# A change to a kernel

A Trainium2 kernel in raw Bass. Each change is traced through the code before it is run; then its result is given, and at the end why.

## The kernel

This version passes the check below. Parts that the changes do not touch are left out, as marked.

~~~python
from contextlib import ExitStack
import concourse.bass as bass
from concourse import mybir
P = 128
F32 = mybir.dt.float32
I32 = mybir.dt.int32
BF16 = mybir.dt.bfloat16
U32 = mybir.dt.uint32
ALU = mybir.AluOpType
ACT = mybir.ActivationFunctionType
AX = mybir.AxisListType
ONE_TAG = 0x40000000
DST_BITS = 13
# ... lines 14 to 19 stand in the diff
    E = src.shape[0]
    H, D, _ = W_heads.shape
    HD = H * D
    HID = W1.shape[1]
    NE = Wg.shape[1]
    NT = -(-N // P)
    LASTP = N - (NT - 1) * P
    KF = C // P
    KH = HD // P
    HR = HD + H
    HR2 = C + 4
    MC = HID // P
    EP = 125
    EC = E // EP
    SC = 1024
    PC = SC - EC
    FB = SC.bit_length() - 1
    GT = 2
    UG = 8
    NG = -(-((E + NT * (GT * P - 1)) // (GT * P)) // UG) * UG
    NTL = NG * GT
    US = UG * GT
    HV = H - 3
    SURPLUS = ((NT * P + P - 1) << DST_BITS) | PAD_DST | ONE_TAG
    assert EP * EC == E and P * PC >= NT * (GT * P - 1) and NTL <= SC and N <= NT * P < PAD_DST
# ... lines 45 to 47 left out
    BT = 4
    NB1 = -(-NT // BT)
    NB2 = -(-((N + NE * (P - 1)) // P) // BT)
    TT = NB2 * BT
    T_SURPLUS = (NE << DST_BITS) | PAD_DST | ONE_TAG
    assert P * TPC >= NE * (P - 1) and TT <= TC and NB2 % 2 == 0 and NB1 % 2 == 1
    XR = 2 * C + 2
    with ExitStack() as ctx:
        def sb(name, shape, dt=F32):
            return ctx.enter_context(nc.sbuf_tensor(name, shape, dt))
        def ps(name, shape, dt=F32):
            return ctx.enter_context(nc.psum_tensor(name, shape, dt))
        def sem(name):
            return ctx.enter_context(nc.semaphore(name))
        h1_dram = nc.dram_tensor("h1_rows", (NT * P, HR), F32, kind="Internal").ap()
        h2_dram = nc.dram_tensor("h2_rows", (NT * P, HR2), F32, kind="Internal").ap()
        tok_dram = nc.dram_tensor("token_rows", (NT * P, XR), F32, kind="Internal").ap()
        order_dram = nc.dram_tensor("token_order", (P * TC,), F32, kind="Internal").ap()
        WD0 = (NT + 1) * C
        arena = sb("arena", [P, max((NT + 1) * HD, WD0 + NE * MC * C)])
        xn = arena[:, 0:NT * C].rearrange("p (t f) -> p t f", t=NT)
        wraw = arena[:, NT * C:NT * C + KH * C].rearrange("p (c f) -> p c f", c=KH)
        wo0 = NT * C + KH * C
        woraw = arena[:, wo0:wo0 + KF * HD].rearrange("p (m f) -> p m f", m=KF)
        wd_sb = arena[:, WD0:WD0 + NE * MC * C]
        work = sb("work", [P, US * HR])
# ... lines 74 to 80 stand in the diff
        padwini = work[:, 3 * EC + 3 * PC:3 * EC + 4 * PC].bitcast(I32)
        def ring(n, width, depth=2):
# ... lines 83 to 102 stand in the diff
        iota = sb("iota", [P, P])
        iotai = work[:, 3 * EC + 4 * PC:3 * EC + 4 * PC + P].bitcast(I32)
        ones = sb("ones", [P, P])
        wT = sb("wT", [P, KF, HD + 2 * H])
        amat = sb("amat", [P, KH, 2 * H])
# ... lines 108 to 113 stand in the diff
        gcol = sb("gcol", [P, KH])
        becol = sb("becol", [P, KH])
        goutb, beoutb = wT[:, 0, 0:C], wT[:, 1, 0:C]
        stats = sb("stats", [P, NT, 6])
        mean = sb("mean", [P, NT])
        var = sb("var", [P, NT])
        rstd = sb("rstd", [P, NT])
        tmp = sb("tmp", [P, NT])
        xnT = work[:, 8 * HD:9 * HD].rearrange("p (s k q) -> p s k q", s=2, k=KF)
        hrow = ring(11 * HD, HR)
        hraw = ring(11 * HD + 2 * HR, HR)
        bias1 = work[:, 9 * HD:9 * HD + HR]
        bias_s = sb("bias_s", [P, H])
        s_tab = sb("s_tab", [P, (NT + 1) * H])
        s_tab2 = sb("s_tab2", [P, NT + 1])
        keys = [sb("keys_a", [P, SC]), sb("keys_b", [P, SC])]
        var1, rstd1 = (keys[0][:, n * NT * H:(n + 1) * NT * H] for n in range(2))
        mean1, tmp1 = (keys[1][:, n * NT * H:(n + 1) * NT * H] for n in range(2))
        xT = [k[:, :].rearrange("p (k q) -> p k q", k=KF) for k in keys]
        cnt = sb("cnt", [P, NT])
        tot = sb("tot", [P, NT + 1])
        toti = sb("toti", [P, NT], I32)
        padf = sb("padf", [P, NT])
        padcum = sb("padcum", [P, NT])
        zeros = sb("zeros", [P, NT])
        sgn = sb("sgn", [P, 1])
        sgni = sb("sgni", [P, 1], I32)
        dst_idx = sb("dst_idx", [P, NTL], I32)
        src_lo = sb("src_lo", [P, NTL])
        win_i = sb("win_i", [P, NG], I32)
        win_pe = sb("win_pe", [P, NG // 4], I32)
        win_dve = sb("win_dve", [P, NG // 4], I32)
        staged = sb("staged", [P, 2, US // 2], I32)
# ... lines 147 to 149 left out
        s_rest = keys[0][:, 0:2 * (NT + 1) * H].rearrange("p (a n) -> p a n", a=2)
# ... lines 151 to 153 left out
        scaled = sb("scaled", [P, 2 * GT * HD])
        scaled1 = scaled[:, :].rearrange("p (s u f) -> p s u f", s=2, u=GT)
        scaled2 = scaled[:, 0:2 * GT * P].rearrange("p (s u f) -> p s u f", s=2, u=GT)
        w1_sb = scaled[:, :].rearrange("p (k f) -> p k f", k=KF)
        assert 2 * GT * HD == KF * HID
        b1c = sb("b1c", [P, MC])
        wg_sb = sb("wg_sb", [P, MC, NE])
        bg_sb = sb("bg_sb", [NE, 1])
# ... lines 162 to 167 stand in the diff
        picki = sb("picki", [P, NT], I32)
        tpadno = sb("tpadno", [P, TPC], I32)
        tpadnof = sb("tpadnof", [P, TPC])
# ... lines 171 to 176 stand in the diff
        st_from = sb("st_from", [P, 2, BT], I32)
        st_to = sb("st_to", [P, 2, BT], I32)
        orow = arena[:, 0:2 * BT * C].rearrange("p (s c) -> p s c", s=2 * BT)
        bd_sb = arena[0:1, 2 * BT * C:(2 * BT + NE) * C]
        big = ps("big", [P, 4, 512])
        tps = ps("tps", [P, 2, 512])
# ... lines 183 to 193 left out
        class Agg:
            def __init__(self, n):
                self.staged = sem(f"idx_staged{n}")
                self.got = [sem(f"got{n}_{c}") for c in range(US)]
# ... lines 198 to 206 left out
                self.mm = sem(f"agg_mm{n}")
                self.added = sem(f"added{n}")
        agg = [Agg(1), Agg(2)]
        sums, centred = sem("sums"), sem("centred")
        x1_scaled, x1t_mm, elu_act, elu_u, h2_mm, h2_ready = (sem("x1_scaled"), sem("x1t_mm"), sem("elu_act"),
# ... lines 212 to 218 stand in the diff
        xn2_ready, xn2T_mm, xn2T_ready = sem("xn2_ready"), sem("xn2T_mm"), sem("xn2T_ready")
        up_mm, up_ready, lg_mm, lg_ready = sem("up_mm"), sem("up_ready"), sem("lg_mm"), sem("lg_ready")
        tok_stored = [sem("tok_stored0"), sem("tok_stored1")]
        lexp_asked, lexp_done, prob_ready, prob_stored = (sem("lexp_asked"), sem("lexp_done"), sem("prob_ready"),
                                                          sem("prob_stored"))
# ... lines 224 to 227 left out
        xt2_mm, xt2_ready, up2_mm, up2_ready = sem("xt2_mm"), sem("xt2_ready"), sem("up2_mm"), sem("up2_ready")
        y_mm, o_ready, sto_done, out_done = sem("y_mm"), sem("o_ready"), sem("sto_done"), sem("out_done")
        def wait(eng, s, n):
            if not (isinstance(n, int) and n <= 0):
                eng.wait_ge(s, n)
        def pool_wait(s, n):
# ... lines 234 to 239 stand in the diff
            step(0, 0)
            step(1, 1)
            m = n // 2
            with eng.Fori(1, m) as i:
                step(2 * i, 0)
                step(2 * i + 1, 1)
            for t in range(2 * m, n + extra):
                step(t, t % 2)
# ... lines 248 to 255 left out
        def cols(t, width):
            return bass.ds(t * width, width)
# ... lines 258 to 275 left out
        br2_ready, y_batch, bd_in = sem("br2_ready"), sem("y_batch"), sem("bd_in")
# ... lines 277 to 290 left out
        def _(sp):
            sp.dma_start(srcdst[0:EP, 0, :], src.rearrange("(p c) -> p c", p=EP)).then_inc(edges_in, 16)
            sp.dma_start(srcdst[0:EP, 1, :], dst.rearrange("(p c) -> p c", p=EP)).then_inc(edges_in, 16)
            sp.wait_ge(zero_x, 2)
            sp.dma_start(xn[:, 0:NT - 1, :], x[0:(NT - 1) * P, :].rearrange("(t p) f -> p t f", p=P)).then_inc(x_in, 16)
            sp.dma_start(xn[0:LASTP, NT - 1, :], x[(NT - 1) * P:N, :]).then_inc(x_in, 16)
            sp.dma_start(wraw, W_heads.rearrange("h d f -> (h d) f").rearrange("(c p) f -> p c f", p=P)).then_inc(w_in, 16)
            sp.dma_start(woraw, W_out.rearrange("(m p) f -> p m f", p=P)).then_inc(w_in, 16)
            def column(to, v):
                sp.dma_start(to, v.rearrange("(c p) -> p c", p=P), allow_slow_non_contiguous=True).then_inc(w_in, 16)
# ... lines 301 to 315 left out
            def store1(t, j):
                wait(sp, biased, t + 1)
                sp.dma_start(h1_dram[cols(t, P), :], hrow[:, j, :]).then_inc(h_stored[j], 16)
            steps(sp, NT, 0, store1)
            for to, vec in ((goutb, g_out), (beoutb, beta_out)):
                sp.dma_start(to, vec.rearrange("(o n) -> o n", o=1).broadcast_to([P, C])).then_inc(gb_in, 16)
            def store2(t, j):
                wait(sp, h2_ready, t + 1)
                sp.dma_start(h2_dram[cols(t, P), :], hrow[:, j, 0:HR2]).then_inc(h2_stored[j], 16)
            steps(sp, NT, 0, store2)
            sp.wait_ge(h2_mm, NT)
            for e in range(NE):
                sp.dma_start(wd_sb[:, e * MC * C:(e + 1) * MC * C].rearrange("p (c f) -> p c f", c=MC),
# ... lines 329 to 353 stand in the diff
            sp.wait_ge(order_out, 16)
            sp.dma_start(tord[:, :].bitcast(F32), order_dram.rearrange("(c p) -> p c", p=P),
                         allow_slow_non_contiguous=True).then_inc(order_in, 16)
            sp.wait_ge(out_done, 16 * TT)
        @block.gpsimd
        def _(pool):
# ... lines 360 to 366 left out
            pool.iota(padno, pattern=[[1, PC]], base=0, channel_multiplier=PC).then_inc(consts, 1)
# ... lines 368 to 371 left out
            pool.memset(s_tab[:, NT * H:(NT + 1) * H], 0.0).then_inc(consts, 1)
            pool.memset(s_tab2[:, NT:NT + 1], 0.0).then_inc(consts, 1)
            pool.memset(hrow[:, :, :], 0.0).then_inc(consts, 1)
            def add_bias(t, j):
                pool_wait(h_ready, t + 1)
                if isinstance(t, int):
# ... lines 378 to 380 left out
                pool.tensor_tensor(hrow[:, j, 0:HR], hraw[:, j, :], bias1[:, 0:HR], ALU.add).then_inc(biased, 1)
            pool.wait_ge(bias_ready, 1)
            steps(pool, NT, 0, add_bias)
            def gathers(a, table, rows, width, used):
                def turn(i):
                    for half in range(2):
                        lo = half * (US // 2)
                        first = UG * i + half * (UG // 2)
                        pool_wait(used, first - UG // 2)
                        pool.tensor_copy(staged[:, half, :], dst_idx[:, bass.ds(US * i + lo, US // 2)]).then_inc(a.staged, 1)
                        pool_wait(a.staged, 2 * i + half + 1)
                        for c in range(lo, lo + US // 2):
                            pool.indirect_dma_start(rows[:, c, 0:width], None, table[:, :],
                                                    bass.IndirectOffsetOnAxis(ap=staged[:, half, c - lo:c - lo + 1].bitcast(U32),
# ... lines 395 to 400 left out
            pool.wait_ge(h_stored[1], 16 * (NT // 2))
            gathers(agg[0], h1_dram, got1, HR, agg[0].mm)
            pool.wait_ge(h2_stored[0], 16 * ((NT + 1) // 2))
            pool.wait_ge(h2_stored[1], 16 * (NT // 2))
            gathers(agg[1], h2_dram, got2, HR2, agg[1].mm)
# ... lines 406 to 413 stand in the diff
                    pool_wait(o_ready, BT * (b - 1))
                    pool.tensor_copy(st_from[:, j, :], tok_from[:, bass.ds(BT * b, BT)]).then_inc(st_done, 1)
                    pool_wait(st_done, b + 1)
                    for q in range(BT):
                        c = BT * j + q
                        pool.indirect_dma_start(tok[:, c, :], None, tok_dram[:, :],
                                                bass.IndirectOffsetOnAxis(ap=st_from[:, j, q:q + 1].bitcast(U32), axis=0)
                                                ).then_inc(tok_in[c], 16)
                if is_in(b - 1, NB2):
                    k = 1 - j
                    pool_wait(out_done, 16 * BT * (b - 1))
                    pool.tensor_copy(st_to[:, k, :], tok_to[:, bass.ds(BT * (b - 1), BT)]).then_inc(sto_done, 1)
                    pool_wait(sto_done, b)
                    for q in range(BT):
                        pool_wait(o_ready, BT * (b - 1) + q + 1)
                        pool_wait(out_done, 16 * (BT * (b - 1) + q))
                        pool.indirect_dma_start(out[:, :], bass.IndirectOffsetOnAxis(ap=st_to[:, k, q:q + 1].bitcast(U32), axis=0),
                                                orow[:, BT * k + q, :], None, bounds_check=N - 1, oob_is_err=False
                                                ).then_inc(out_done, 16)
            steps(pool, NB2, 1, tokens)
        @block.vector
        def _(v):
            def done(ins):
                chain[0] += 1
                return ins.then_inc(dve, 1)
            def settle():
                v.wait_ge(dve, chain[0])
            asked = [0]
            def inverse_root(var_, y, t_):
# ... lines 443 to 450 left out
                done(v.tensor_tensor(t_, y, y, ALU.mult))
                settle()
                done(v.tensor_tensor(t_, t_, var_, ALU.mult))
                settle()
                done(v.tensor_scalar(t_, t_, -0.5, 1.5, ALU.mult, ALU.add))
                settle()
                done(v.tensor_tensor(y, y, t_, ALU.mult))
                settle()
            def finish_stats():
                settle()
                done(v.tensor_tensor(mean[:, :], stats[:, :, 1], stats[:, :, 4], ALU.add))
                done(v.tensor_tensor(tmp[:, :], stats[:, :, 1], stats[:, :, 4], ALU.subtract))
                done(v.tensor_tensor(var[:, :], stats[:, :, 2], stats[:, :, 5], ALU.add))
                settle()
                done(v.tensor_scalar(mean[:, :], mean[:, :], 0.5, None, ALU.mult))
                done(v.tensor_tensor(tmp[:, :], tmp[:, :], tmp[:, :], ALU.mult))
                done(v.tensor_scalar(var[:, :], var[:, :], 1.0 / C, LN_EPS, ALU.mult, ALU.add))
                settle()
                done(v.scalar_tensor_tensor(var[:, :], tmp[:, :], 0.25, var[:, :], ALU.mult, ALU.add))
                inverse_root(var[:, :], rstd[:, :], tmp[:, :])
                v.sem_inc(rstd_done, 1)
            v.wait_ge(edges_in, 32)
            v.wait_ge(consts, 10)
            done(v.memset(zeros[:, :], 0.0))
# ... lines 475 to 489 stand in the diff
            v.wait_ge(x_in, 32)
            for t in range(NT):
                done(v.bn_stats(stats[:, t, :], xn[:, t, :]))
            finish_stats()
            for t in range(NT):
                v.tensor_scalar(xn[:, t, :], xn[:, t, :], mean[:, t:t + 1], rstd[:, t:t + 1],
                                ALU.subtract, ALU.mult).then_inc(xn_ready, 1)
            v.wait_ge(wt_mm, 2 * KH + 2)
            v.tensor_tensor(brow2[:, :], brow2[:, :], big[0:1, 3, 0:C + 2], ALU.subtract).then_inc(br2_ready, 1)
            counted = [0]
            def pad_keys(nw, unit, pno, pnof, pwin, pwini, to, tag, step_, offset):
# ... lines 501 to 505 left out
                done(v.tensor_tensor(padf[:, 0:nw], tot[:, 1:nw + 1], tot[:, 0:nw], ALU.subtract))
                settle()
                done(v.tensor_scalar(toti[:, 0:nw], padf[:, 0:nw], float(unit - 1), None, ALU.add))
                settle()
                sh = unit.bit_length() - 1
                done(v.tensor_scalar(toti[:, 0:nw], toti[:, 0:nw], sh, sh, ALU.logical_shift_right, ALU.logical_shift_left))
                settle()
                done(v.tensor_tensor(padf[:, 0:nw], toti[:, 0:nw], padf[:, 0:nw], ALU.subtract))
# ... lines 514 to 516 left out
                done(v.tensor_tensor_scan(padcum[:, 0:nw], padf[:, 0:nw], zeros[:, 0:nw], 0.0, ALU.add, ALU.add))
                for w in range(nw):
                    settle()
                    done(v.scalar_tensor_tensor(pwin, pnof, padcum[:, w:w + 1], pwin, ALU.is_ge, ALU.add))
                settle()
                done(v.tensor_scalar(pwini, pwin, float(step_), float(offset), ALU.mult, ALU.add))
# ... lines 523 to 624 left out
            def split_scores(tab, nh):
# ... lines 626 to 628 left out
                for k in range(3):
                    to = parts[:, :, k, :]
# ... lines 631 to 642 left out
            def aggregate(a, layer):
                nh, width, got, hr = (H, HD, got1, HR) if layer == 0 else (1, C, got2, HR2)
                windows = Windows(v, win_dve, -1)
                def step(g, j):
# ... lines 647 to 655 left out
                    if is_in(g + 2, NG):
# ... lines 657 to 663 left out
                        v.tensor_tensor(score[:, k % 4, :, 0:nh], big[:, 2 + k % 2, 0:GT * nh].rearrange("p (u h) -> p u h", u=GT),
                                        got[:, GT * k:GT * k + GT, width:width + nh], ALU.add).then_inc(a.score, 1)
                        wait(v, a.score, g + 3)
                        v.scalar_tensor_tensor(lrel[:, k % 4, :, 0:nh], score[:, k % 4, :, 0:nh], LEAK, score[:, k % 4, :, 0:nh],
                                               ALU.mult, ALU.max).then_inc(a.lrel, 1)
                    k = (j + 1) % UG
                    if is_in(g + 1, NG):
                        wait(v, a.exp, g + 2)
                        wait(v, a.mm, g)
                        if layer == 0:
                            for u in range(GT):
                                ins = v.tensor_tensor(
# ... lines 676 to 678 left out
                            ins.then_inc(a.scaled, 1)
                        else:
                            v.tensor_tensor(scaled2[:, k % 2, :, :], hot[:, k, :, :],
                                            ew[:, k % 4, :, 0:1].broadcast_to([P, GT, P]), ALU.mult).then_inc(a.scaled, 1)
                    if is_in(g - 1, NG):
# ... lines 684 to 686 left out
                        to = arena[:, bass.ds(w * width, width)]
                        v.tensor_tensor(to, to, big[:, (j + 1) % 2, 0:width], ALU.add).then_inc(a.added, 1)
# ... lines 689 to 691 left out
            def head_stats(t, j):
                for h in range(H):
                    ins = v.bn_stats(hstats[:, (t * H + h) * 6:(t * H + h + 1) * 6], arena[:, t * HD + h * D:t * HD + (h + 1) * D])
                ins.then_inc(sums, 1)
# ... lines 696 to 700 left out
            done(v.tensor_tensor(tmp1, hs[:, :, 1], hs[:, :, 4], ALU.subtract))
            done(v.tensor_tensor(var1, hs[:, :, 2], hs[:, :, 5], ALU.add))
            settle()
            done(v.tensor_scalar(mean1, mean1, 0.5, None, ALU.mult))
            done(v.tensor_tensor(tmp1, tmp1, tmp1, ALU.mult))
            done(v.tensor_scalar(var1, var1, 1.0 / D, LN_EPS, ALU.mult, ALU.add))
            settle()
            done(v.scalar_tensor_tensor(var1, tmp1, 0.25, var1, ALU.mult, ALU.add))
# ... lines 709 to 711 left out
            def x1_tile(t, j):
                if is_in(t, NT):
                    tile = arena[:, cols(t, HD)].rearrange("p (h d) -> p h d", h=H)
                    v.tensor_tensor(tile, tile, by_head(mean1[:, cols(t, H)]), ALU.subtract).then_inc(centred, 1)
                    wait(v, centred, t + 1)
                    wait(v, x1t_mm, t - 1)
                    v.tensor_tensor(x1s[:, j, :].rearrange("p (h d) -> p h d", h=H), tile, by_head(rstd1[:, cols(t, H)]),
                                    ALU.mult).then_inc(x1_scaled, 1)
                if is_in(t - 1, NT):
                    wait(v, elu_act, t)
                    wait(v, h2_mm, t - 2)
                    v.scalar_tensor_tensor(u1[:, 1 - j, :], ex1[:, 1 - j, :], 1.0, re1[:, 1 - j, :],
                                           ALU.min, ALU.add).then_inc(elu_u, 1)
            steps(v, NT, 1, x1_tile)
            v.wait_ge(x1t_mm, NT)
            done(v.memset(arena[:, 0:(NT + 1) * C], 0.0))
            settle()
            v.wait_ge(s2_ready, NT)
            split_scores(s_tab2[:, :], 1)
            aggregate(agg[1], 1)
            def stat2(t, j):
                v.bn_stats(stats[:, bass.ds(t, 1), :].rearrange("p o s -> p (o s)"), arena[:, cols(t, C)]).then_inc(sum_done, 1)
            steps(v, NT, 0, stat2)
# ... lines 735 to 781 stand in the diff
            done(v.tensor_reduce(lgmax[:, :], lg, AX.X, ALU.max))
            settle()
            done(v.tensor_tensor(lg, lg, each(lgmax[:, :]), ALU.subtract))
            settle()
            v.sem_inc(lexp_asked, 1)
            v.wait_ge(lexp_done, 1)
            done(v.tensor_reduce(prob[:, :], lgx, AX.X, ALU.add))
# ... lines 789 to 794 left out
            done(v.tensor_scalar(lgx, lg, 0.0, float(NE), ALU.is_lt, ALU.mult))
            settle()
            done(v.tensor_tensor(lgx, lgx, eiota[:, :].rearrange("p (o e) -> p o e", o=1).broadcast_to([P, NT, NE]), ALU.add))
            done(v.memset(pick[:, :], float(2 * NE)))
            settle()
            done(v.tensor_reduce(pick[:, 0:NT - 1], lgx[:, 0:NT - 1, :], AX.X, ALU.min))
            done(v.tensor_reduce(pick[0:LASTP, NT - 1:NT], lgx[0:LASTP, NT - 1:NT, :], AX.X, ALU.min))
            settle()
            for e in range(NE):
                done(v.tensor_scalar(tmp[:, :], pick[:, :], float(e), 0.0, ALU.is_le, ALU.add, accum_out=cnt_e[:, e:e + 1]))
                settle()
            v.sem_inc(cnt_ready, 1)
            done(v.memset(tkeys[0][:, 0:TC].bitcast(I32), T_SURPLUS))
# ... lines 808 to 811 left out
            done(v.tensor_tensor(tkeys[0][:, 0:NT - 1].bitcast(I32), picki[:, 0:NT - 1], tokno[:, 0:NT - 1], ALU.bitwise_or))
            done(v.tensor_tensor(tkeys[0][0:LASTP, NT - 1:NT].bitcast(I32), picki[0:LASTP, NT - 1:NT],
                                 tokno[0:LASTP, NT - 1:NT], ALU.bitwise_or))
# ... lines 815 to 828 left out
            def outputs(b, j):
                for q in range(BT):
# ... lines 831 to 834 left out
                    v.scalar_tensor_tensor(orow[:, c, :], keyps[:, q % 2, 0:C], tok[:, c, 2 * C:2 * C + 1], tok[:, c, 0:C],
                                           ALU.mult, ALU.add).then_inc(o_ready, 1)
            steps(v, NB2, 0, outputs)
        @block.scalar
        def _(act):
            act.dma_start(brow[:, 0:HD], b_heads.rearrange("h d -> (h d)").rearrange("(o n) -> o n", o=1)).then_inc(bh_in, 16)
            act.dma_start(brow2[:, 0:C], b_out.rearrange("(o n) -> o n", o=1)).then_inc(bh_in, 16)
            asked = [0]
            def root(y, v_):
                asked[0] += 1
                act.wait_ge(sqrt_asked, asked[0])
                act.activation(y, v_, ACT.Sqrt).then_inc(sqrt_done, 1)
# ... lines 847 to 851 left out
            for c in range(KH):
                act.wait_ge(wt_mm, KH + c + 1)
                act.activation(woT[:, c, 0:C], tps[:, c % 2, 0:C], ACT.Copy).then_inc(wt_ready, 1)
# ... lines 855 to 857 left out
            act.activation(brow[:, HD:HD + 2 * H], big[0:1, 2, 0:2 * H], ACT.Copy).then_inc(wt_ready, 1)
# ... lines 859 to 863 left out
            act.activation(bias1[:, HD:HR], big[:, 1, H:2 * H], ACT.Copy).then_inc(bias_ready, 1)
            act.activation(bias_s[:, :], big[:, 1, 0:H], ACT.Copy).then_inc(wt_ready, 2)
            def rows1(t, j):
# ... lines 867 to 870 left out
                act.activation(s_tab[:, cols(t, H)], big[:, 2 * j + 1, 0:H], ACT.Copy).then_inc(s_ready, 1)
                wait(act, biased, t - 1)
                act.activation(hraw[:, j, 0:HD], big[:, 2 * j, 0:HD], ACT.Copy)
                act.activation(hraw[:, j, HD:HR], big[:, 2 * j + 1, H:2 * H], ACT.Copy).then_inc(h_ready, 1)
            act.wait_ge(consts, 10)
            steps(act, NT, 0, rows1)
            def weights(a, layer):
                nh = H if layer == 0 else 1
                def step(g, j):
# ... lines 880 to 884 left out
                    if is_in(g + 2, NG):
# ... lines 886 to 888 left out
                        act.activation(ew[:, k, :, 0:nh], lrel[:, k, :, 0:nh], ACT.Exp, scale=-1.0).then_inc(a.exp, 1)
                    if layer == 0 and is_in(g + 1, NG):
# ... lines 891 to 893 left out
                        for u in range(GT):
                            for h in range(HV, H):
                                ins = act.activation(scaled1[:, k % 2, u, h * D:(h + 1) * D], got1[:, GT * k + u, h * D:(h + 1) * D],
                                                     ACT.Copy, scale=ew[:, k % 4, u, h:h + 1])
                        ins.then_inc(a.scaled_act, 1)
                group_steps(act, step)
            weights(agg[0], 0)
            root(rstd1, var1)
            def elu1(t, j):
                if is_in(t, NT):
                    wait(act, x1t_mm, t + 1)
                    wait(act, elu_u, t - 1)
                    for c in range(KH):
                        z = tps[:, j, c * P:(c + 1) * P]
                        act.activation(ex1[:, j, c * P:(c + 1) * P], z, ACT.Exp, bias=becol[:, c:c + 1], scale=gcol[:, c:c + 1])
                        ins = act.activation(re1[:, j, c * P:(c + 1) * P], z, ACT.Relu, bias=becol[:, c:c + 1], scale=gcol[:, c:c + 1])
                    ins.then_inc(elu_act, 1)
                if is_in(t - 2, NT):
                    wait(act, h2_mm, t - 1)
                    if isinstance(t, int):
# ... lines 914 to 916 left out
                    act.activation(s_tab2[:, cols(t - 2, 1)], big[:, j, C:C + 1], ACT.Copy).then_inc(s2_ready, 1)
# ... lines 918 to 921 left out
            for t in range(4):
                elu1(t, t % 2)
            with act.Fori(2, NT // 2) as i:
                elu1(2 * i, 0)
                elu1(2 * i + 1, 1)
# ... lines 927 to 960 stand in the diff
            pe.wait_ge(cnt_ready, 1)
            pe.matmul(keyps[:, 0, 0:NT], ones[0:EP, :], cnt[0:EP, :], start=True, stop=True).then_inc(cnt_mm, 1)
            pe.wait_ge(w_in, 16 * (2 + 7 + 2 * H + 2))
            for c in range(2 * KH):
                if c >= 2:
                    pe.wait_ge(wt_ready, c - 1)
                for k in range(KF):
                    raw = wraw[:, c, k * P:(k + 1) * P] if c < KH else woraw[:, k, (c - KH) * P:(c - KH + 1) * P]
                    last = pe.transpose(tps[:, c % 2, k * P:(k + 1) * P], raw, ident[:, :])
                last.then_inc(wt_mm, 1)
            for k in range(KF):
# ... lines 972 to 976 left out
            for c in range(KH):
                for m in range(KF):
                    pe.matmul(big[:, 0, 2 * c:2 * c + 2], woraw[:, m, c * P:(c + 1) * P], a2[:, m, :],
                              start=(m == 0), stop=(m == KF - 1))
            for m in range(KF):
                last = pe.matmul(big[0:1, 3, 0:2], bocol[:, m:m + 1], a2[:, m, :], start=(m == 0), stop=(m == KF - 1))
# ... lines 983 to 985 left out
            for c in range(KH):
                last = pe.matmul(big[0:1, 3, 0:C + 2], ones[:, 0:1], woT[:, c, :], start=(c == 0), stop=(c == KH - 1))
            last.then_inc(wt_mm, 1)
            pe.matmul(big[:, 0, 0:HD], ones[0:1, :], brow[:, 0:HD], start=True, stop=True)
            pe.matmul(big[:, 1, 0:2 * H], ones[0:1, :], brow[:, HD:HD + 2 * H], start=True, stop=True).then_inc(wt_mm, 1)
            def turn_x(t, j):
                wait(pe, xn_ready, t + 1)
                wait(pe, xt_ready, t - 1)
                for k in range(KF):
# ... lines 995 to 1019 left out
            def sums_of(a, layer):
# ... lines 1021 to 1023 left out
                def step(g, j):
# ... lines 1025 to 1032 left out
                    if is_in(g + 3, NG):
# ... lines 1034 to 1037 left out
                        for u in range(GT):
                            for part in range(3):
                                last = pe.matmul(big[:, 2 + k % 2, u * nh:(u + 1) * nh], hotT[:, k % 2, u, :],
                                                 tab[:, bass.ds(w * (3 * nh) + part * nh, nh)], start=(part == 0), stop=(part == 2))
                        last.then_inc(a.src_mm, 1)
                    if is_in(g, NG):
# ... lines 1044 to 1056 left out
            def h2(t, j):
                if is_in(t, NT):
                    wait(pe, x1_scaled, t + 1)
                    wait(pe, elu_act, t - 1)
                    for c in range(KH):
                        last = pe.transpose(tps[:, j, c * P:(c + 1) * P], x1s[:, j, c * P:(c + 1) * P], ident[:, :])
                    last.then_inc(x1t_mm, 1)
                if is_in(t - 1, NT):
                    k = 1 - j
                    wait(pe, elu_u, t)
                    wait(pe, h2_ready, t - 2)
                    for c in range(KH):
                        pe.matmul(big[:, k, 0:C + 2], u1[:, k, c * P:(c + 1) * P], woT[:, c, :], start=(c == 0), stop=False)
# ... lines 1070 to 1077 stand in the diff
                    wait(pe, t_ready, BT * b + q - 1)
                    for k in range(KF):
                        last = pe.transpose(tps[:, q % 2, k * P:(k + 1) * P], src_of(j, q)[:, k * P:(k + 1) * P], ident[:, :])
                    last.then_inc(t_mm, 1)
                wait(pe, t_ready, BT * b + nq)
                for c in range(MC):
                    wait(pe, u_ready, MC * b + c - 3)
                    for k in range(KF):
                        last = pe.matmul(big[:, c % 4, 0:nq * P], w1_sb[:, k, c * P:(c + 1) * P], xT[j][:, k, 0:nq * P],
                                         start=(k == 0), stop=(k == KF - 1))
                    last.then_inc(u_mm, 1)
            pe.wait_ge(w1_in, 16)
            def logit_batch(b, j):
                nq = last1(b)
                up(b, j, nq, lambda j, q: xn2[:, BT * j + q, :], lambda b, j, q: wait(pe, xn2_ready, BT * b + q + 1),
                   xn2T_mm, xn2T_ready, up_mm, up_ready)
                wait(pe, up_ready, MC * (b + 1))
                wait(pe, lgT_ready, b)
                for c in range(MC):
                    last = pe.matmul(keyps[0:NE, 0, 0:nq * P], wg_sb[:, c, :], hT[:, c, 0:nq * P],
                                     start=(c == 0), stop=(c == MC - 1))
                last.then_inc(lg_mm, 1)
            def logit_turn(b, j):
# ... lines 1101 to 1103 left out
                for q in range(last1(b)):
                    last = pe.transpose(keyps[:, 1, q * NE:(q + 1) * NE], lgT[0:NE, q * P:(q + 1) * P], ident[0:NE, 0:NE])
# ... lines 1106 to 1109 left out
            steps(pe, NB1, 0, logit_both)
            pe.wait_ge(cnt_ready, 2)
            pe.matmul(keyps[:, 0, 0:NE], ones[:, :], cnt_e[:, :], start=True, stop=True).then_inc(cnt_mm, 1)
# ... lines 1113 to 1119 left out
            pe.wait_ge(wd_in, 16 * NE)
            pe.wait_ge(order_dec, 1)
            pe.wait_ge(bd_in, 16)
            def expert_batch(b, j):
# ... lines 1124 to 1129 left out
                wait(pe, up2_ready, MC * (b + 1))
# ... lines 1131 to 1140 left out
                pe.sem_inc(y_batch, 1)
# ... lines 1142 to 1163 left out
~~~

## The check

Each version is built for the chip and then run in the instruction-level simulator with its race detector on. The run must end, and the outputs must be finite and agree with the reference within bounds. A version can fail by a data race, a semaphore race, a deadlock, NaN or inf, wrong values, a read of memory that it has not written, or a refusal by the build. The simulator fills memory that was never written with NaN and refuses most reads of bytes that still belong to an earlier tile.

## Change 1, to the kernel above

~~~diff
--- before.py
+++ after.py
@@ -14,6 +14,7 @@
 PAD_DST = (1 << DST_BITS) - 1
 LN_EPS = 1e-5
 LEAK = 0.2
+ROOT_SEED = 0x5f3759df
 def build(nc, x, src, dst, W_heads, b_heads, a_heads, g_heads, beta_heads, W_out, b_out, a_out, g_out, beta_out,
           W1, b1, Wg, bg, Wd, bd, out):
     N, C = x.shape
@@ -74,7 +75,8 @@
         got1 = work[:, :].rearrange("p (s r) -> p s r", s=US)
         got2 = work[:, 0:US * HR2].rearrange("p (s r) -> p s r", s=US)
         srcdst = work[:, 0:2 * EC].bitcast(I32).rearrange("p (a c) -> p a c", a=2)
-        srcf = work[:, 2 * EC:3 * EC]
+        src_win = work[:, 2 * EC:3 * EC]
+        src_winb = work[:, 3 * EC + 4 * PC + P:3 * EC + 4 * PC + P + EC // 2].bitcast(BF16)
         padno = work[:, 3 * EC:3 * EC + PC].bitcast(I32)
         padnof = work[:, 3 * EC + PC:3 * EC + 2 * PC]
         padwin = work[:, 3 * EC + 2 * PC:3 * EC + 3 * PC]
@@ -83,20 +85,14 @@
             return work[:, n:n + depth * width].rearrange("p (s w) -> p s w", s=depth)
         hstats = work[:, 10 * HD:10 * HD + NT * H * 6]
         assert 10 * HD + NT * H * 6 <= US * HR
+        x1s = ring(8 * HD, HD)
         ex1 = ring(2 * HD, HD)
         re1 = ring(4 * HD, HD)
         u1 = ring(6 * HD, HD)
-        x1s = ring(8 * HD, HD)
-        yb = ring(0, C)
-        zb = ring(2 * C, C)
-        ex2 = ring(4 * C, C)
-        re2 = ring(6 * C, C)
-        u2 = ring(8 * C, C)
-        xre = ring(10 * C, C)
         hT = work[:, 0:MC * BT * P].rearrange("p (c q) -> p c q", c=MC)
         tok = work[:, MC * BT * P:MC * BT * P + 2 * BT * XR].rearrange("p (s r) -> p s r", s=2 * BT)
-        xn2 = work[:, MC * BT * P:MC * BT * P + 2 * BT * C].rearrange("p (s r) -> p s r", s=2 * BT)
-        lg = work[:, MC * BT * P + 2 * BT * C:MC * BT * P + 2 * BT * C + NT * NE].rearrange("p (t e) -> p t e", t=NT)
+        xn2 = tok[:, :, C:2 * C]
+        assert MC * BT * P + 2 * BT * XR <= US * HR
         lgx = work[:, 0:NT * NE].rearrange("p (t e) -> p t e", t=NT)
         assert MC * BT * P + 2 * BT * XR <= US * HR and MC * BT * P + 2 * BT * C + NT * NE <= US * HR
         ident = sb("ident", [P, P])
@@ -108,6 +104,8 @@
         bcol = sb("bcol", [P, KH])
         brow = sb("brow", [1, HD + 2 * H])
         woT = sb("woT", [P, KH, C + 2])
+        xre = wT[:, :, :].rearrange("p k f -> p (k f)")[:, 0:BT * C].rearrange("p (q c) -> p q c", q=BT)
+        lg = woT[:, :, :].rearrange("p k f -> p (k f)")[:, 0:NT * NE].rearrange("p (t e) -> p t e", t=NT)
         a2 = sb("a2", [P, KF, 2])
         bocol = sb("bocol", [P, KF])
         brow2 = sb("brow2", [1, C + 2])
@@ -162,6 +160,8 @@
         eiota = sb("eiota", [P, NE])
         lgmax = sb("lgmax", [P, NT])
         prob = sb("prob", [P, NT])
+        bst = sb("bst", [P, BT, 6])
+        bsm = sb("bsm", [P, 4, BT])
         pick = sb("pick", [P, NT])
         cnt_e = sb("cnt_e", [P, NE])
         tokno = sb("tokno", [P, NT], I32)
@@ -171,6 +171,7 @@
         tpadwin = sb("tpadwin", [P, TPC])
         tpadwini = sb("tpadwini", [P, TPC], I32)
         hotf = hot[:, :, :, :].rearrange("p a b c -> p (a b c)")
+        expz = hotf[:, 0:BT * C].rearrange("p (q c) -> p q c", q=BT)
         lgT = hotf[:, 8 * P:8 * P + BT * P]
         tkeys = [hotf[:, n * P:(n + 1) * P] for n in range(2)]
         tord, tok_to, tok_from, exp_i, exp_c, exp_b = (hotf[:, 2 * P + n * TC:2 * P + (n + 1) * TC].bitcast(I32) for n in range(6))
@@ -212,7 +213,7 @@
                                                               sem("elu_u"), sem("h2_mm"), sem("h2_ready"))
         s2_ready = sem("s2_ready")
         h2_stored = [sem("h2_stored0"), sem("h2_stored1")]
-        xre_in = [sem("xre_in0"), sem("xre_in1")]
+        xre_in, small, small_y, exp2_done = sem("xre_in"), sem("small"), sem("small_y"), sem("exp2_done")
         w1_in, wd_in, sum_done = sem("w1_in"), sem("wd_in"), sem("sum_done")
         y_norm, z_ready, elu2_act, u2_done, x2_done = (sem("y_norm"), sem("z_ready"), sem("elu2_act"),
                                                             sem("u2_done"), sem("x2_done"))
@@ -234,6 +235,8 @@
             wait(nc.gpsimd, s, n)
             if not isinstance(n, int):
                 nc.gpsimd.sem_inc(pool_gate, 1)
+        def last1(b):
+            return BT if not isinstance(b, int) or b < NB1 - 1 else NT - BT * (NB1 - 1)
         def is_in(t, n):
             return not isinstance(t, int) or 0 <= t < n
         def steps(eng, n, extra, step):
@@ -329,25 +332,27 @@
                              Wd[e].rearrange("(c p) f -> p c f", p=P)).then_inc(wd_in, 16)
             sp.wait_ge(agg[1].mm, NG)
             sp.dma_start(w1_sb, W1.rearrange("(k p) f -> p k f", p=P)).then_inc(w1_in, 16)
-            def reload(t, j):
-                wait(sp, x2_done, t - 1)
-                if isinstance(t, int) and t == NT - 1:
-                    sp.dma_start(xre[0:LASTP, j, :], x[(NT - 1) * P:N, :]).then_inc(xre_in[j], 16)
-                else:
-                    sp.dma_start(xre[:, j, :], x[cols(t, P), :]).then_inc(xre_in[j], 16)
-            steps(sp, NT, 0, reload)
-            def store_tok(b, j):
-                for q in range(BT if not isinstance(b, int) or b < NB1 - 1 else NT - BT * (NB1 - 1)):
-                    t = BT * b + q
-                    wait(sp, xn2_ready, t + 1)
-                    sp.dma_start(tok_dram[cols(t, P), 0:C], arena[:, cols(t, C)]).then_inc(tok_stored[j], 16)
-                    sp.dma_start(tok_dram[cols(t, P), C:2 * C], xn2[:, BT * j + q, :]).then_inc(tok_stored[j], 16)
-            steps(sp, NB1, 0, store_tok)
+            def node_batch(b, j):
+                if is_in(b, NB1):
+                    wait(sp, x2_done, b)
+                    if isinstance(b, int) and b == NB1 - 1:
+                        sp.dma_start(xre[0:LASTP, 0, :], x[(NT - 1) * P:N, :]).then_inc(xre_in, 16)
+                    else:
+                        sp.dma_start(xre,
+                                     x[bass.ds(b * BT * P, BT * P), :].rearrange("(q p) c -> p q c", p=P)).then_inc(xre_in, 16)
+                if is_in(b - 1, NB1):
+                    k = 1 - j
+                    nq = BT if not isinstance(b, int) or b - 1 < NB1 - 1 else NT - BT * (NB1 - 1)
+                    wait(sp, xn2_ready, BT * (b - 1) + nq)
+                    rows = tok_dram[bass.ds((b - 1) * BT * P, nq * P), :].rearrange("(q p) c -> p q c", p=P)
+                    sp.dma_start(rows[:, :, 0:2 * C], tok[:, BT * k:BT * k + nq, 0:2 * C]).then_inc(tok_stored[k], 16)
+            assert NT - BT * (NB1 - 1) == 1
+            steps(sp, NB1, 1, node_batch)
             sp.wait_ge(prob_ready, 1)
             sp.dma_start(tok_dram.rearrange("(t p) r -> p t r", p=P)[:, :, 2 * C:2 * C + 2],
                          prob2[:, :, :]).then_inc(prob_stored, 16)
-            sp.wait_ge(tok_stored[0], 32 * (NT - BT * (NB1 // 2)))
-            sp.wait_ge(tok_stored[1], 32 * BT * (NB1 // 2))
+            sp.wait_ge(tok_stored[0], 16 * (NB1 - NB1 // 2))
+            sp.wait_ge(tok_stored[1], 16 * (NB1 // 2))
             sp.dma_start(bd_sb, bd.rearrange("(o e) c -> o (e c)", o=1)).then_inc(bd_in, 16)
             sp.wait_ge(order_ready, 1)
             sp.dma_start(order_dram.rearrange("(p c) -> p c", p=P), tkeys[T_END][:, 0:TC]).then_inc(order_out, 16)
@@ -406,8 +411,8 @@
             pool.wait_ge(order_dec, 1)
             pool.wait_ge(prob_stored, 16)
             nb = -(-NB1 // 2)
-            pool.wait_ge(tok_stored[0], 32 * (NT - BT * (NB1 // 2)))
-            pool.wait_ge(tok_stored[1], 32 * BT * (NB1 // 2))
+            pool.wait_ge(tok_stored[0], 16 * (NB1 - NB1 // 2))
+            pool.wait_ge(tok_stored[1], 16 * (NB1 // 2))
             pool.wait_ge(lg_mm, NB1)
             def tokens(b, j):
                 if is_in(b, NB2):
@@ -475,15 +480,16 @@
             done(v.memset(keys[0][:, :].bitcast(I32), SURPLUS))
             done(v.tensor_copy(iota[:, :], iotai[:, :]))
             done(v.tensor_copy(eiota[:, :], iotai[:, 0:NE]))
-            done(v.tensor_copy(srcf[0:EP, :], srcdst[0:EP, 0, :]))
-            settle()
+            done(v.tensor_scalar(src_win[0:EP, :].bitcast(I32), srcdst[0:EP, 0, :], 7, None, ALU.logical_shift_right))
+            settle()
+            done(v.tensor_copy(src_winb[0:EP, :], src_win[0:EP, :].bitcast(I32)))
             ki = keys[0][0:EP, 0:EC].bitcast(I32)
             done(v.tensor_scalar(ki, srcdst[0:EP, 0, :], DST_BITS, ONE_TAG, ALU.logical_shift_left, ALU.bitwise_or))
             settle()
             done(v.tensor_tensor(ki, ki, srcdst[0:EP, 1, :], ALU.bitwise_or))
             for w in range(NT):
                 settle()
-                done(v.tensor_scalar(keys[1][0:EP, 0:EC], srcf[0:EP, :], float((w + 1) * P), 0.0, ALU.is_lt, ALU.add,
+                done(v.tensor_scalar(keys[1][0:EP, 0:EC // 2].bitcast(BF16), src_winb[0:EP, :], w + 0.5, 0.0, ALU.is_lt, ALU.add,
                                      accum_out=cnt[0:EP, w:w + 1]))
             settle()
             v.sem_inc(cnt_ready, 1)
@@ -735,47 +741,79 @@
             v.wait_ge(sum_done, NT)
             finish_stats()
             v.wait_ge(gb_in, 32)
-            def x2_tile(t, j):
-                if is_in(t, NT):
-                    v.scalar_tensor_tensor(yb[:, j, :], arena[:, cols(t, C)], mean[:, cols(t, 1)], goutb,
-                                           ALU.subtract, ALU.mult).then_inc(y_norm, 1)
-                    wait(v, y_norm, t + 1)
-                    wait(v, elu2_act, t - 1)
-                    v.scalar_tensor_tensor(zb[:, j, :], yb[:, j, :], rstd[:, cols(t, 1)], beoutb,
-                                           ALU.mult, ALU.add).then_inc(z_ready, 1)
-                if is_in(t - 1, NT):
-                    k = 1 - j
-                    wait(v, elu2_act, t)
-                    v.scalar_tensor_tensor(u2[:, k, :], ex2[:, k, :], 1.0, re2[:, k, :], ALU.min, ALU.add).then_inc(u2_done, 1)
-                    wait(v, u2_done, t)
-                    if isinstance(t, int):
-                        v.wait_ge(xre_in[k], 16 * ((t - 1) // 2 + 1))
+            NEWTON = 3
+            OPS = 9 + 4 * NEWTON
+            def batch(b, j):
+                if is_in(b, NB1):
+                    nq = last1(b)
+                    x2 = tok[:, BT * j:BT * j + nq, 0:C]
+                    if isinstance(b, int):
+                        wait(v, tok_stored[j], 16 * (b // 2))
                     else:
-                        v.wait_ge(xre_in[k], 8 * (t - 1 - k) + 16)
-                    tile = arena[:, cols(t - 1, C)]
-                    v.scalar_tensor_tensor(tile, u2[:, k, :], -1.0, xre[:, k, :], ALU.add, ALU.add).then_inc(x2_done, 1)
-                    wait(v, x2_done, t)
-                    v.bn_stats(stats[:, bass.ds(t - 1, 1), :].rearrange("p o s -> p (o s)"), tile).then_inc(sum_done, 1)
-            steps(v, NT, 1, x2_tile)
-            v.wait_ge(sum_done, 2 * NT)
-            finish_stats()
-            def logits(b, j):
-                if is_in(b, NB1):
-                    wait(v, tok_stored[j], 16 * BT * (b - j))
+                        v.wait_ge(tok_stored[j], 8 * (b - j))
                     wait(v, xn2T_mm, BT * (b - 1))
-                    for q in range(BT if not isinstance(b, int) or b < NB1 - 1 else NT - BT * (NB1 - 1)):
+                    for q in range(nq):
                         t = BT * b + q
-                        v.tensor_scalar(xn2[:, BT * j + q, :], arena[:, cols(t, C)], mean[:, cols(t, 1)], rstd[:, cols(t, 1)],
+                        v.scalar_tensor_tensor(x2[:, q, :], arena[:, cols(t, C)], mean[:, cols(t, 1)], goutb,
+                                               ALU.subtract, ALU.mult).then_inc(y_norm, 1)
+                    for q in range(nq):
+                        t = BT * b + q
+                        wait(v, y_norm, t + 1)
+                        v.scalar_tensor_tensor(x2[:, q, :], x2[:, q, :], rstd[:, cols(t, 1)], beoutb,
+                                               ALU.mult, ALU.add).then_inc(z_ready, 1)
+                    wait(v, elu2_act, b + 1)
+                    v.scalar_tensor_tensor(x2, expz[:, 0:nq, :], 1.0, x2, ALU.min, ALU.add).then_inc(u2_done, 1)
+                    wait(v, u2_done, b + 1)
+                    wait(v, xre_in, 16 * (b + 1))
+                    v.scalar_tensor_tensor(x2, x2, -1.0, xre[:, 0:nq, :], ALU.add, ALU.add).then_inc(x2_done, 1)
+                    wait(v, x2_done, b + 1)
+                    n = [0]
+                    def small_op(ins):
+                        n[0] += 1
+                        ins.then_inc(small, 1)
+                    def small_settle():
+                        wait(v, small, OPS * b + n[0])
+                    for q in range(nq):
+                        ins = v.bn_stats(bst[:, q, :], x2[:, q, :])
+                    small_op(ins)
+                    small_settle()
+                    m, vr, y, w = (bsm[:, k, 0:nq] for k in range(4))
+                    small_op(v.tensor_tensor(m, bst[:, 0:nq, 1], bst[:, 0:nq, 4], ALU.add))
+                    small_op(v.tensor_tensor(w, bst[:, 0:nq, 1], bst[:, 0:nq, 4], ALU.subtract))
+                    small_op(v.tensor_tensor(vr, bst[:, 0:nq, 2], bst[:, 0:nq, 5], ALU.add))
+                    small_settle()
+                    small_op(v.tensor_scalar(m, m, 0.5, None, ALU.mult))
+                    small_op(v.scalar_tensor_tensor(w, w, 0.25, w, ALU.mult, ALU.mult))
+                    small_op(v.tensor_scalar(vr, vr, 1.0 / C, LN_EPS, ALU.mult, ALU.add))
+                    small_settle()
+                    small_op(v.tensor_tensor(vr, vr, w, ALU.add))
+                    small_settle()
+                    small_op(v.tensor_scalar(w.bitcast(I32), vr.bitcast(I32), 1, None, ALU.logical_shift_right))
+                    small_settle()
+                    v.tensor_scalar(y.bitcast(I32), w.bitcast(I32), -1.0, float(ROOT_SEED), ALU.mult, ALU.add).then_inc(small_y, 1)
+                    wait(v, small_y, b + 1)
+                    for _ in range(NEWTON):
+                        small_op(v.tensor_tensor(w, y, y, ALU.mult))
+                        small_settle()
+                        small_op(v.tensor_tensor(w, w, vr, ALU.mult))
+                        small_settle()
+                        small_op(v.tensor_scalar(w, w, -0.5, 1.5, ALU.mult, ALU.add))
+                        small_settle()
+                        small_op(v.tensor_tensor(y, y, w, ALU.mult))
+                        small_settle()
+                    assert n[0] == OPS
+                    for q in range(nq):
+                        v.tensor_scalar(xn2[:, BT * j + q, :], x2[:, q, :], bsm[:, 0, q:q + 1], bsm[:, 2, q:q + 1],
                                         ALU.subtract, ALU.mult).then_inc(xn2_ready, 1)
                 if is_in(b - 1, NB1):
+                    nq = BT if not isinstance(b, int) or b - 1 < NB1 - 1 else NT - BT * (NB1 - 1)
                     wait(v, lg_mm, b)
-                    nq = BT if not isinstance(b, int) or b - 1 < NB1 - 1 else NT - BT * (NB1 - 1)
                     wait(v, lgt_mm, b - 1)
                     v.tensor_scalar(lgT[0:NE, 0:nq * P], keyps[0:NE, 0, 0:nq * P], bg_sb[:, 0:1], None, ALU.add).then_inc(lgT_ready, 1)
                     flat = lg.rearrange("p t e -> p (t e)")
                     wait(v, lgt_mm, b)
                     v.tensor_copy(flat[:, bass.ds((b - 1) * BT * NE, nq * NE)], keyps[:, 1, 0:nq * NE]).then_inc(lg_ready, 1)
-            steps(v, NB1, 1, logits)
+            steps(v, NB1, 1, batch)
             v.wait_ge(lg_ready, NB1)
             def each(ap):
                 return ap.rearrange("p (t o) -> p t o", o=1).broadcast_to([P, NT, NE])
@@ -927,34 +965,35 @@
             for t in range(2 * (NT // 2), NT + 2):
                 elu1(t, t % 2)
             weights(agg[1], 1)
-            root(rstd[:, :], var[:, :])
-            def elu2(t, j):
-                wait(act, z_ready, t + 1)
-                wait(act, u2_done, t - 1)
-                act.activation(ex2[:, j, :], zb[:, j, :], ACT.Exp)
-                act.activation(re2[:, j, :], zb[:, j, :], ACT.Relu).then_inc(elu2_act, 1)
-            steps(act, NT, 0, elu2)
-            root(rstd[:, :], var[:, :])
-            def hidden(b, j, nq, t_mm, t_ready, u_mm, u_ready, used, to, x_used):
+            def elu2(b, j):
+                wait(act, z_ready, BT * b + last1(b))
+                wait(act, u2_done, b)
+                x2 = tok[:, BT * j:BT * j + last1(b), 0:C]
+                act.activation(expz[:, 0:last1(b), :], x2, ACT.Exp).then_inc(exp2_done, 1)
+                wait(act, exp2_done, b + 1)
+                act.activation(x2, x2, ACT.Relu).then_inc(elu2_act, 1)
+            def hidden(b, j, nq, t_mm, t_ready, u_mm, u_ready, used, x_used, between=None):
                 for q in range(nq):
                     wait(act, t_mm, BT * b + q + 1)
                     if q == 0:
                         wait(act, x_used, MC * (b - 1))
-                    act.activation(to(j)[:, :, q * P:(q + 1) * P], tps[:, q % 2, 0:KF * P].rearrange("p (k q) -> p k q", k=KF),
+                    act.activation(xT[j][:, :, q * P:(q + 1) * P], tps[:, q % 2, 0:KF * P].rearrange("p (k q) -> p k q", k=KF),
                                    ACT.Copy).then_inc(t_ready, 1)
                 wait(act, used, b)
                 for c in range(MC):
                     wait(act, u_mm, MC * b + c + 1)
                     act.activation(hT[:, c, 0:nq * P], big[:, c % 4, 0:nq * P], ACT.Gelu, bias=b1c[:, c:c + 1]).then_inc(u_ready, 1)
-            def last1(b):
-                return BT if not isinstance(b, int) or b < NB1 - 1 else NT - BT * (NB1 - 1)
-            steps(act, NB1, 0, lambda b, j: hidden(b, j, last1(b), xn2T_mm, xn2T_ready, up_mm, up_ready, lg_mm,
-                                                   lambda j: xT[j], up_mm))
+                    if between and c == 2:
+                        between()
+            def nodes(b, j):
+                hidden(b, j, last1(b), xn2T_mm, xn2T_ready, up_mm, up_ready, lg_mm, up_mm,
+                       (lambda: elu2(b + 1, 1 - j)) if is_in(b + 1, NB1) else None)
+            elu2(0, 0)
+            steps(act, NB1, 0, nodes)
             act.wait_ge(lexp_asked, 1)
             act.activation(lgx, lg, ACT.Exp).then_inc(lexp_done, 1)
             act.wait_ge(prob_stored, 16)
-            steps(act, NB2, 0, lambda b, j: hidden(b, j, BT, xt2_mm, xt2_ready, up2_mm, up2_ready, y_batch,
-                                                   lambda j: xT[j], up2_mm))
+            steps(act, NB2, 0, lambda b, j: hidden(b, j, BT, xt2_mm, xt2_ready, up2_mm, up2_ready, y_batch, up2_mm))
         @block.tensor
         def _(pe):
             pe.wait_ge(consts, 10)
@@ -1070,8 +1109,6 @@
                     pe.matmul(big[:, k, 0:C + 2], ones[0:1, :], brow2[:, :], start=False, stop=True).then_inc(h2_mm, 1)
             steps(pe, NT, 1, h2)
             sums_of(agg[1], 1)
-            def last1(b):
-                return BT if not isinstance(b, int) or b < NB1 - 1 else NT - BT * (NB1 - 1)
             def up(b, j, nq, src_of, ready_of, t_mm, t_ready, u_mm, u_ready):
                 for q in range(nq):
                     ready_of(b, j, q)
~~~

### Trace

1. Hunks in order.
- `ROOT_SEED` is added.
- `srcf` becomes `src_win` (int32) plus `src_winb` (bf16) in `work`.
- The old x2 rings are dropped. `xn2` becomes `tok[:, :, C:2 * C]`.
- `xre` becomes a view of `wT`, and `lg` a view of `woT`.
- `bst` and `bsm` are new. `expz` is a view of `hotf`.
- Semaphores `xre_in` (now single), `small`, `small_y` and `exp2_done` are set. `last1` is hoisted.
- SP: `reload` and `store_tok` merge into `node_batch`. The `tok_stored` totals change there and on Pool.
- Scalar: two `root(rstd[:, :], var[:, :])` calls are removed, `elu2` works by batch, and `hidden` gains `between`.
- PE: the local `last1` is removed.

2. Sizes. `xT` splits 1024 columns by KF and must hold BT*P = 512, and `assert 2 * GT * HD == KF * HID` must hold. The fitting shape is C = 256, KF = 2, HD = 512, HID = 1024, MC = 8. With H = 8, `work` has 16*520 = 8320 columns. `hT` takes 4096 and `tok` 8*514 = 4112, so 8208 fits.

3. Does the counting still hold? src >> 7 is the window, and `w + 0.5` under `is_lt` counts windows 0..w, the same set as src < (w+1)*128. Windows stay below 64, exact in bf16. `src_winb` starts at 4096 - EC + 128, just after `iotai`, so it misses `padwini`. The copy into it follows a settle, and the loop opens with another. An odd EC would cut the view short, but E is not printed. The accumulator output `cnt` stays fp32.

4. `wT` has shape [P, 2, HD + 2H], which is 1056 columns flat. `xre` takes flat columns 0..1023. Who else lives there? The unchanged line `goutb, beoutb = wT[:, 0, 0:C], wT[:, 1, 0:C]` puts `goutb` at columns 0..255 and `beoutb` at 528..783. Both lie inside `xre`: slot q = 0 covers `goutb`, and slots q = 2 and 3 cover `beoutb`.

5. Writers of those bytes. SP issues the two broadcasts of `g_out` and `beta_out` with `.then_inc(gb_in, 16)` after `store1`. Later, after `sp.wait_ge(agg[1].mm, NG)`, it reaches `node_batch(0, 0)`. There `wait(sp, x2_done, 0)` is no wait at all, and the x load into all of `xre` is issued. The printed SP code never waits on `gb_in`; the printed waiter is `v.wait_ge(gb_in, 32)`, after `finish_stats()`. Could a chain still order the two writes? `h2_ready`, `h2_mm` and `agg[1].mm` do not rest on `gb_in` in any printed line; whether Pool's waits on `h2_stored`, for later stores issued by SP, order the two writes by way of `agg[1].mm` is left open. The Trainium skill, under DMA, says two DMAs through one engine are not ordered and only the completion semaphore orders them. So two DMA writes reach `goutb`, and SP has no printed wait on `gb_in` between them.

6. Readers of those bytes. In batch 0, Vector reads `goutb` for `y_norm` at t = 0..3 and `beoutb` for `z_ready`. Its `wait(v, xre_in, 16 * (b + 1))` comes only afterwards. The load of x has no wait for those reads, so this is an unordered pair. Had the load landed first, g_out would be rows of x. In batch 1, `goutb` is x for certain, since `xre_in` reached 16 in batch 0 and nothing reloads the vector. Wrong values would follow even in a favourable order.

7. Removed roots. Vector still calls `finish_stats()` after `stat2`, and that calls `inverse_root(var, rstd, tmp)`. The opening lines of `inverse_root` are left out, but its `asked = [0]` matches `root`'s `sqrt_asked` and `sqrt_done`. In the earlier version this call was paired with `root(rstd[:, :], var[:, :])` straight after `weights(agg[1], 1)`. After the change ScalarE goes from `weights` to `elu2(0, 0)`, which waits for `z_ready` at 4. If `inverse_root` waits on `sqrt_done`, Vector stops before any `z_ready`, and ScalarE stops for Vector. The printed lines point strongly at this deadlock, though the deciding wait is not shown.

8. Which comes earlier? SP's `xre` load needs only `agg[1].mm` at NG and the `W1` load issued. The stall forms after the final aggregation as well, but it is noticed only when nothing can advance. The conflicting DMA write is issued before that.

9. `lg` in `woT`: NT*NE columns written from batch 1. The last printed reader of `woT` is PE in `h2`, finished before aggregation 2. `expz` takes 1024 columns of `hotf`, and `lgT` begins at 8*128 = 1024, so the two do not meet. `hot` is in use only until aggregation 2 ends.

10. Token slots. For j = 0, b = 2, Vector waits for `tok_stored[0]` at 8*2 = 16, which is one store. For b = 3, j = 1: 8*2 = 16. These are the right counts. SP's totals (NB1+1)/2 and NB1//2 stores agree. `xn2T_mm` at BT*(b-1) protects the older `xn2` slots.

11. `small` counts. Nine plus 4*3 gives 21. Listed: bn_stats 1, three sums 2-4, three scalings 5-7, add 8, shift 9, then 12. The assertion holds. The multiply by -1 plus seed on integers rounds in fp32 by some tens of units, harmless before three Newton steps.

12. The ScalarE loop runs `elu2(b + 1)` after c = 2 of `hidden(b)`. Its `z_ready` needs Vector's batch b+1, which Vector issues without waiting on batch b's logits. `xn2T_mm` at BT*b is already due by then. No further cycle is seen.

13. Weighing. The overlap of `xre` with `goutb` and `beoutb` is certain from printed lines, and the `xre` load is issued before the probable stall on `sqrt_done` is noticed. The race detector should name the accesses to `wT`. The stall is the close second, and wrong values would follow if neither stopped the run.

Verdict before the run: it fails with a data race (chance of passing: 2 in 100).

### Result

The version deadlocked.

~~~text
DeadlockException: Deadlock detected!
simulate(): machine quiescent with 28 timeline(s) still parked — deadlock:
  core 0 I-169: parked on SemWait { wait: SyncWait { sync_type: semaphore, id: 205, ant_name: Some("x2_done"), wait_mode: sem_ge_imm, wait_value: Some(1), wait_reg: None }, receive_overhead_ns: 0 }
  core 0 I-3900: parked on SemWait { wait: SyncWait { sync_type: semaphore, id: 108, ant_name: Some("sqrt_done"), wait_mode: sem_ge_imm, wait_value: Some(3), wait_reg: None }, receive_overhead_ns: 7 }
  core 0 I-5786: parked on SemWait { wait: SyncWait { sync_type: semaphore, id: 202, ant_name: Some("z_ready"), wait_mode: sem_ge_imm, wait_value: Some(4), wait_reg: None }, receive_overhead_ns: 8 }
  core 0 I-578: parked on SemWait { wait: SyncWait { sync_type: semaphore, id: 222, ant_name: Some("order_dec"), wait_mode: sem_ge_imm, wait_value: Some(1), wait_reg: None }, receive_overhead_ns: 8 }
[cut]
~~~

## Trying a fix

Step 7 found this stall: I-3900 is likely Vector at `sqrt_done` 3, I-5786 ScalarE at `z_ready` 4. The third `root` call must return. Steps 4 to 6 found the `xre` overlap, cured by moving `goutb` and `beoutb`. The message is cut.

~~~diff
--- before.py
+++ after.py
@@ -112,5 +112,6 @@
         gcol = sb("gcol", [P, KH])
         becol = sb("becol", [P, KH])
-        goutb, beoutb = wT[:, 0, 0:C], wT[:, 1, 0:C]
+        goutb, beoutb = woT[:, KH - 2, 0:C], woT[:, KH - 1, 0:C]
+        assert NT * NE <= (KH - 2) * (C + 2)
         stats = sb("stats", [P, NT, 6])
         mean = sb("mean", [P, NT])
@@ -321,6 +322,4 @@
                 sp.dma_start(h1_dram[cols(t, P), :], hrow[:, j, :]).then_inc(h_stored[j], 16)
             steps(sp, NT, 0, store1)
-            for to, vec in ((goutb, g_out), (beoutb, beta_out)):
-                sp.dma_start(to, vec.rearrange("(o n) -> o n", o=1).broadcast_to([P, C])).then_inc(gb_in, 16)
             def store2(t, j):
                 wait(sp, h2_ready, t + 1)
@@ -328,4 +327,6 @@
             steps(sp, NT, 0, store2)
             sp.wait_ge(h2_mm, NT)
+            for to, vec in ((goutb, g_out), (beoutb, beta_out)):
+                sp.dma_start(to, vec.rearrange("(o n) -> o n", o=1).broadcast_to([P, C])).then_inc(gb_in, 16)
             for e in range(NE):
                 sp.dma_start(wd_sb[:, e * MC * C:(e + 1) * MC * C].rearrange("p (c f) -> p c f", c=MC),
@@ -966,4 +967,5 @@
                 elu1(t, t % 2)
             weights(agg[1], 1)
+            root(rstd[:, :], var[:, :])
             def elu2(b, j):
                 wait(act, z_ready, BT * b + last1(b))
@@ -990,5 +992,5 @@
                        (lambda: elu2(b + 1, 1 - j)) if is_in(b + 1, NB1) else None)
             elu2(0, 0)
-            steps(act, NB1, 0, nodes)
+            steps(act, NB1 - 2, 2, nodes)
             act.wait_ge(lexp_asked, 1)
             act.activation(lgx, lg, ACT.Exp).then_inc(lexp_done, 1)
~~~

The root answers `sqrt_done` 3. The vectors sit in `woT` behind `lg`, loaded after `h2_mm` reaches NT. A hidden stall is mended too: with odd NB1, the loop's last `elu2(b + 1, 1 - j)` took the one-tile batch for BT tiles and waited for `z_ready` at NT + 3. `steps(act, NB1 - 2, 2, nodes)` unrolls that turn. Risks are NT*NE above 516 and races in left-out lines. Chance of passing: 77 in 100.

The patched version passed the check.

The check passed, so the restored `root` call cures the stall; that the parked wait was Vector's rested on the left-out opening of `inverse_root`. Moving `goutb` and `beoutb`, and unrolling the last turns, were not run alone, so neither is proven by itself. Their load now waits for `h2_mm` at NT. The assertion on NT*NE held. The patched version was not run on a chip.

## Why change 1 failed

The rule comes from the code and the message: every root that Vector requests needs its matching call on ScalarE. Before the change, `root(rstd[:, :], var[:, :])` after `weights(agg[1], 1)` served the request made in `finish_stats()`. The Trainium skill's page on debugging hangs names unsatisfiable semaphore waits as a cause, so a chip would hang too (not run).

The trace in hindsight. Step 7 found the cause; steps 8 and 13 ranked it below the overlap of `xre` with `goutb` and `beoutb`. Step 8 assumed that a conflicting write, once issued, is reported first. SP's park on `x2_done` shows that batch 0's `xre` load had been issued, yet the printed message names only the deadlock. Why no race was reported is not shown.

Step 6's reads lie in `batch`, behind the stalled `finish_stats()`, so this version never reaches them. That was visible from `v.wait_ge(gb_in, 32)` and `batch` standing after that call. Against that pair the stall deserved first place; the two DMA writes of step 5 do not lie behind it.

The overlap is still a real defect in the code: `xre` would destroy both vectors for batch 1 (not run). The patched version keeps `xre` in `wT` and moves both vectors to the last two rows of `woT`, behind `lg`.

Step 12 did not test `last1(b + 1)` where b is a loop register. By the printed lines it yields BT even for the last, one-tile batch, so ScalarE would wait for `z_ready` at NT + 3 where Vector gives only NT. Step 12 thus missed a second stall. The patched version makes those turns static, but no run isolated that.

To carry over. When a change removes a helper call on one engine, count the requests the other engine still makes and match each with a server. Rank a stall ahead of races or wrong values whose accesses lie behind it.
